# A change to a kernel

A Trainium2 kernel in raw Bass. Each change is traced through the code before it is run; then its result is given, and at the end why.

## The reference

~~~python
import numpy as np
import jax
import jax.numpy as jnp
def _softmax(x, axis=-1):
    return jax.nn.softmax(x, axis=axis)
def _gelu(x):
    return jax.nn.gelu(x, approximate=True)
def _silu(x):
    return jax.nn.silu(x)
def _sigmoid(x):
    return jax.nn.sigmoid(x)
def _layernorm(x, axis=-1, eps=1e-05):
    m = jnp.mean(x, axis=axis, keepdims=True)
    v = jnp.var(x, axis=axis, keepdims=True)
    return (x - m) / jnp.sqrt(v + eps)
def _scatter_add(tgt, idx, src, axis=0):
    return tgt.at[idx].add(src)
def _segment_sum(src, seg, n):
    return jax.ops.segment_sum(src, seg, n)
kernel_name = 'mk_macaron_d1_jaxref_r8_b4aebe'
def setup_inputs(seed: int=0):
    np.random.seed(seed)
    _w = jnp.asarray
    def _L0_attn_setup():
        import jax, jax.numpy as jnp
        import numpy as np
        EMBED_DIM = 128
        NUM_HEADS = 16
        HEAD_DIM = EMBED_DIM // NUM_HEADS
        FEATURE_EPS = 1e-06
        DEN_EPS = 1e-06
        key = jax.random.key(seed)
        k_x, k_qw, k_qb, k_ow, k_ob = jax.random.split(key, 5)
        b, l = (2, 256)
        x = jax.random.normal(k_x, (b, l, EMBED_DIM), dtype=jnp.float32)
        s = 1.0 / np.sqrt(EMBED_DIM)
        qkv_w = jax.random.uniform(k_qw, (3 * EMBED_DIM, EMBED_DIM), minval=-s, maxval=s, dtype=jnp.float32)
        qkv_b = jax.random.uniform(k_qb, (3 * EMBED_DIM,), minval=-s, maxval=s, dtype=jnp.float32)
        out_w = jax.random.uniform(k_ow, (EMBED_DIM, EMBED_DIM), minval=-s, maxval=s, dtype=jnp.float32)
        out_b = jax.random.uniform(k_ob, (EMBED_DIM,), minval=-s, maxval=s, dtype=jnp.float32)
        return {'x': x, 'qkv_w': qkv_w, 'qkv_b': qkv_b, 'out_w': out_w, 'out_b': out_b}
    _L0_attn_in = _L0_attn_setup()
    def _L0_ffn_setup():
        import jax, jax.numpy as jnp
        import numpy as np
        B, S, DIM = (4, 256, 128)
        INTER = int(int(DIM * 4) * 0.25)
        E = 32 - 1
        K = 4 - 1
        def _gelu(t):
            return jax.nn.gelu(t, approximate=False)
        key = jax.random.key(seed)
        ks = jax.random.split(key, 12)
        s = 0.02
        return {'x': jax.random.normal(ks[0], (B, S, DIM), jnp.float32), 'ws1': jax.random.normal(ks[1], (DIM, INTER), jnp.float32) * s, 'bs1': jnp.zeros((INTER,), jnp.float32), 'ws2': jax.random.normal(ks[2], (INTER, DIM), jnp.float32) * s, 'bs2': jnp.zeros((DIM,), jnp.float32), 'We1': jax.random.normal(ks[3], (E, DIM, INTER), jnp.float32) * s, 'Be1': jnp.zeros((E, INTER), jnp.float32), 'We2': jax.random.normal(ks[4], (E, INTER, DIM), jnp.float32) * s, 'Be2': jnp.zeros((E, DIM), jnp.float32), 'Wr': jax.random.normal(ks[5], (DIM, E), jnp.float32) * s, 'br': jnp.zeros((E,), jnp.float32)}
    _L0_ffn_in = _L0_ffn_setup()
    _d = {'L0_attn_x': _L0_attn_in['x'], 'L0_attn_qkv_w': _L0_attn_in['qkv_w'], 'L0_attn_qkv_b': _L0_attn_in['qkv_b'], 'L0_attn_out_w': _L0_attn_in['out_w'], 'L0_attn_out_b': _L0_attn_in['out_b'], 'L0_ffn_ws1': _L0_ffn_in['ws1'], 'L0_ffn_bs1': _L0_ffn_in['bs1'], 'L0_ffn_ws2': _L0_ffn_in['ws2'], 'L0_ffn_bs2': _L0_ffn_in['bs2'], 'L0_ffn_We1': _L0_ffn_in['We1'], 'L0_ffn_Be1': _L0_ffn_in['Be1'], 'L0_ffn_We2': _L0_ffn_in['We2'], 'L0_ffn_Be2': _L0_ffn_in['Be2'], 'L0_ffn_Wr': _L0_ffn_in['Wr'], 'L0_ffn_br': _L0_ffn_in['br']}
    _x0 = _d['L0_attn_x']
    _d['L0_attn_x'] = jax.random.normal(jax.random.fold_in(jax.random.key(seed), 1), (4, 1024, 128), dtype=_x0.dtype)
    del _x0
    return _d
def reference(L0_attn_x, L0_attn_qkv_w, L0_attn_qkv_b, L0_attn_out_w, L0_attn_out_b, L0_ffn_ws1, L0_ffn_bs1, L0_ffn_ws2, L0_ffn_bs2, L0_ffn_We1, L0_ffn_Be1, L0_ffn_We2, L0_ffn_Be2, L0_ffn_Wr, L0_ffn_br):
    def _L0_attn_ref(x, qkv_w, qkv_b, out_w, out_b):
        import jax, jax.numpy as jnp
        import numpy as np
        EMBED_DIM = 128
        NUM_HEADS = 16
        HEAD_DIM = EMBED_DIM // NUM_HEADS
        FEATURE_EPS = 1e-06
        DEN_EPS = 1e-06
        b, l, e = x.shape
        qkv = (x @ qkv_w.T + qkv_b).reshape(b, l, 3, NUM_HEADS, HEAD_DIM)
        qkv = jnp.transpose(qkv, (2, 0, 3, 1, 4))
        q, k, v = (qkv[0], qkv[1], qkv[2])
        q = jax.nn.relu(q) + FEATURE_EPS
        k = jax.nn.relu(k) + FEATURE_EPS
        kv = jnp.cumsum(jnp.einsum('bhld,bhle->bhlde', k, v), axis=2)
        k_cum = jnp.cumsum(k, axis=2)
        num = jnp.einsum('bhld,bhlde->bhle', q, kv)
        den = jnp.maximum(jnp.einsum('bhld,bhld->bhl', q, k_cum)[..., None], DEN_EPS)
        out = num / den
        out = jnp.transpose(out, (0, 2, 1, 3)).reshape(b, l, e)
        return out @ out_w.T + out_b
    def _L0_ffn_ref(x, ws1, bs1, ws2, bs2, We1, Be1, We2, Be2, Wr, br):
        import jax, jax.numpy as jnp
        import numpy as np
        B, S, DIM = (4, 256, 128)
        INTER = int(int(DIM * 4) * 0.25)
        E = 32 - 1
        K = 4 - 1
        def _gelu(t):
            return jax.nn.gelu(t, approximate=False)
        shared = _gelu(x @ ws1 + bs1) @ ws2 + bs2
        aff = jax.nn.softmax(x @ Wr + br, axis=-1)
        vals, idx = jax.lax.top_k(aff, K)
        gates = jnp.sum(jax.nn.one_hot(idx, E, dtype=x.dtype) * vals[..., None], axis=-2)
        gates_e = jnp.moveaxis(gates, -1, 0)
        def step(acc, p):
            W1, B1, W2, B2, g = p
            h = _gelu(x @ W1 + B1)
            return (acc + g[..., None] * (h @ W2 + B2), None)
        routed, _ = jax.lax.scan(step, jnp.zeros_like(x), (We1, Be1, We2, Be2, gates_e))
        return shared + routed + x
    x = L0_attn_x
    x = x + 0.5 * _L0_ffn_ref(_layernorm(x, axis=-1), L0_ffn_ws1, L0_ffn_bs1, L0_ffn_ws2, L0_ffn_bs2, L0_ffn_We1, L0_ffn_Be1, L0_ffn_We2, L0_ffn_Be2, L0_ffn_Wr, L0_ffn_br)
    x = x + _L0_attn_ref(_layernorm(x, axis=-1), L0_attn_qkv_w, L0_attn_qkv_b, L0_attn_out_w, L0_attn_out_b)
    x = x + 0.5 * _L0_ffn_ref(_layernorm(x, axis=-1), L0_ffn_ws1, L0_ffn_bs1, L0_ffn_ws2, L0_ffn_bs2, L0_ffn_We1, L0_ffn_Be1, L0_ffn_We2, L0_ffn_Be2, L0_ffn_Wr, L0_ffn_br)
    return x
_drawn_inputs = setup_inputs
def setup_inputs(seed=0):
    import zlib
    import numpy as np
    out = dict(_drawn_inputs(seed))
    spreads = {'L0_ffn_bs1': (0.0, 0.8),
     'L0_ffn_bs2': (0.0, 0.1),
     'L0_ffn_Be1': (0.0, 0.8),
     'L0_ffn_Be2': (0.0, 0.8),
     'L0_ffn_br': (0.0, 0.8)}
    factors = {'L0_ffn_ws1': 3.602,
     'L0_ffn_ws2': 3.236,
     'L0_ffn_We1': 8.0,
     'L0_ffn_We2': 8.0,
     'L0_ffn_Wr': 8.0}
    for name, (base, spread) in spreads.items():
        noise = np.random.default_rng([zlib.crc32(name.encode()), seed]).standard_normal(out[name].shape)
        drawn = base * np.exp(spread * noise) if base else spread * noise
        out[name] = jnp.asarray(drawn.astype(out[name].dtype))
    for name, factor in factors.items():
        out[name] = (out[name] * factor).astype(out[name].dtype)
    return out
~~~

## The kernel

This version passes the check below. Parts that the changes do not touch are left out, as marked.

~~~python
from contextlib import ExitStack
import concourse.bass as bass
from concourse import mybir
F32 = mybir.dt.float32
BF16 = mybir.dt.bfloat16
I32 = mybir.dt.int32
U32 = mybir.dt.uint32
ALU = mybir.AluOpType
ACT = mybir.ActivationFunctionType
AXX = mybir.AxisListType.X
P = 128
LN_EPS = 1e-5
# ... lines 13 to 15 left out
def macaron_kernel(nc, x_in, qkv_w, qkv_b, out_w, out_b, ws1, bs1, ws2, bs2,
                   we1, be1, we2, be2, wr, br, out):
    BATCH, SEQ, D = x_in.shape
    E, _, F = we1.shape
    TOPK = 3
    HEADS, HD = 16, D // 16
    HA = HD + 1
    TILES = BATCH * SEQ // P
    GROUPS = 2
# ... lines 25 to 30 stand in the diff
    CHUNKS = SLOT_TILES // CH
    RING = 4
    RP = 32
# ... lines 34 to 39 stand in the diff
        rows = [nc.dram_tensor(f"{name}{g}", [SLOT_TILES * P, D], F32, kind="Internal").ap() for g in range(GROUPS)]
        return rows, [r.rearrange("(c u p) d -> p c u d", u=CH, p=P) for r in rows]
    xs_rows, xs_chunks = scratch("xs_rows")
    ys_rows, ys_chunks = scratch("ys_rows")
    with ExitStack() as ctx:
        def sb(name, shape, dt=F32):
# ... lines 46 to 48 left out
        bank = [ctx.enter_context(nc.psum_tensor(f"bank{i}", [P, 512], F32)) for i in range(8)]
        experts = sb("experts", [P, E, W_COLS])
        be1_rows = sb("be1_rows", [E, F])
        be2_aug = sb("be2_aug", [P, 4, D])
        wr_sb = sb("wr_sb", [P, E])
        br_all = sb("br_all", [P, E])
        ws1_sb = sb("ws1_sb", [P, F])
        ws2_sb = sb("ws2_sb", [P, D])
        bs1_col = sb("bs1_col", [P, 1])
        attn_wT = sb("attn_wT", [P, 4, D])
        bias_parts = sb("bias_parts", [1, 3, 4 * D], BF16)
        bias3 = sb("bias3", [3, 4 * D], BF16)
        ident = sb("ident", [P, P])
        tri = sb("tri", [P, P])
        before = sb("before", [P, P], BF16)
        ones = sb("ones", [P, P], BF16)
        head_mask = sb("head_mask", [P, HEADS, HA])
# ... lines 66 to 68 left out
        xn = sb("xn", [P, TILES, D])
        xnT = sb("xnT", [P, GT * P])
        sharedT = sb("sharedT", [P, GT * P])
# ... lines 72 to 86 left out
        top_idf = sb("top_idf", [P, GT, TOPK], BF16)
        one_hot = sb("one_hot", [P, GT, TOPK, E], BF16)
        hot_slots = sb("hot_slots", [P, GT, TOPK, E])
# ... lines 90 to 92 left out
        gatesT = sb("gatesT", [P, QUADS, P])
        half_gate = sb("half_gate", [P, TILES, TOPK])
# ... lines 95 to 98 left out
        run_base = sb("run_base", [P, E])
        zero_row = sb("zero_row", [P, E])
        slot_of = sb("slot_of", [P, GT, E])
        slot_f = sb("slot_f", [P, GT, TOPK])
        slots = sb("slots", [P, TILES, TOPK], U32)
        ended = sb("ended", [P, E])
        tile_expert = sb("tile_expert", [P, 1])
        expert_tab = sb("expert_tab", [1, GROUPS * P], I32)
        y_tok = sb("y_tok", [P, TILES, TOPK, D])
        y_flat = y_tok[:].rearrange("p t k d -> p (t k d)")
        attn_rows = y_flat[:, 0:4 * D].rearrange("p (c d) -> p c d", d=D)
        bias_row = y_flat[0:1, 4 * D:8 * D]
        bias_part = y_flat[0:1, 8 * D:12 * D]
# ... lines 112 to 117 left out
        xaT = sharedT[:, 0:2 * 4 * P].rearrange("p (b n) -> p b n", b=2)
        xa = sharedT[:, 2 * 4 * P:3 * 4 * P].rearrange("p (t d) -> p t d", d=D)
        qk_relu = sb("qk_relu", [P, 2 * D])
        qk = sb("qk", [P, 2, 2 * D])
        v_aug = sb("v_aug", [P, 2, HEADS, HA])
        kv = w_ring[:].rearrange("p r u w -> p (r u w)")[:, 0:2 * HEADS * HA * HD].rearrange(
            "p (b h e d) -> p b h e d", b=2, e=HA, d=HD)
        weighed = hot_slots[:].rearrange("p t k e -> p (t k e)")[:, 0:HEADS * HA * HD].rearrange(
            "p (h e d) -> p h e d", e=HA, d=HD)
        num_den = sb("num_den", [P, HEADS, HA])
# ... lines 128 to 131 left out
        state = sb("state", [P, HEADS * HA])
        x_loaded = [sem(f"x_loaded{g}") for g in range(GROUPS)]
# ... lines 134 to 136 left out
        bias_split = sem("bias_split")
        bias_loaded = sem("bias_loaded")
        zeros_made = sem("zeros_made")
        slots_zeroed = [sem(f"slots_zeroed{g}") for g in range(GROUPS)]
# ... lines 141 to 155 left out
        slots_ready = sem("slots_ready")
        tile_expert_ready = sem("tile_expert_ready")
        expert_row_done = sem("expert_row_done")
        shared_h_done = sem("shared_h_done")
        sharedT_ready = sem("sharedT_ready")
# ... lines 161 to 163 left out
        shared_out_read = sem("shared_out_read")
        router_done = sem("router_done")
        xs_scattered = [sem(f"xs_scattered{g}") for g in range(GROUPS)]
# ... lines 167 to 186 left out
        sums_done = sem("sums_done")
        sums_read = sem("sums_read")
# ... lines 189 to 204 left out
        def chunk_steps(eng, q, step):
            first = q * CHUNKS
            for c in range(2):
                step(first + c, 0, c == 0, False)
            loops = (CHUNKS - 2) // RING - 1
            with eng.Fori(0, loops) as i:
                for c in range(RING):
                    step(first + 2 + c, i, False, False)
            for c in range(2 + RING * loops, CHUNKS):
                step(first + c, 0, False, c == CHUNKS - 1)
        def of_chunk(chunks, c, i):
            if isinstance(i, int):
                return chunks[:, c + RING * i, :, :]
            return chunks[:, bass.ds(i * RING + c, 1), :, :].rearrange("p c u d -> p (c u) d")
        def wait_chunks(eng, semaphore, n, i, each=1):
            if isinstance(i, int):
                if n + RING * i > 0:
                    eng.wait_ge(semaphore, each * (n + RING * i))
            else:
                eng.wait_ge(semaphore, i * (RING * each) + each * n)
        DVE_OUTERS = 6
# ... lines 226 to 232 stand in the diff
                              ).then_inc(kv_ready if n % GT < DVE_OUTERS else kv_ready_pool, 1)
        def wait_outer(eng, n):
            g, t = n // GT, n % GT
            if t < DVE_OUTERS:
                eng.wait_ge(kv_ready, g * DVE_OUTERS + t + 1)
            else:
                eng.wait_ge(kv_ready_pool, g * (GT - DVE_OUTERS) + t - DVE_OUTERS + 1)
        block = ctx.enter_context(nc.Block())
        @block.sync
        def _(sp):
            def load(dst, src, done):
                sp.dma_start(dst, src).then_inc(done, 16)
            def zero_slots(g):
                sp.dma_start(xs_rows[g].rearrange("(t p) d -> p t d", p=P),
                             zeros.unsqueeze(1).broadcast_to([P, SLOT_TILES, D])).then_inc(slots_zeroed[g], 16)
            load(x[:, 0:GT, :], x_tok[:, 0:GT, :], x_loaded[0])
            load(wr_sb[:], wr, router_w_loaded)
            load(br_all[:], br.unsqueeze(0).broadcast_to([P, E]), router_w_loaded)
            load(ws1_sb[:], ws1, router_w_loaded)
            load(ws2_sb[:], ws2, router_w_loaded)
            load(bs1_col[:], bs1.unsqueeze(1), router_w_loaded)
# ... lines 254 to 256 left out
            load(bias_row[:, 0:3 * D], qkv_b.unsqueeze(0), attn_w_loaded)
            load(bias_row[:, 3 * D:4 * D], out_b.unsqueeze(0), attn_w_loaded)
            sp.wait_ge(zeros_made, 2)
            for j in range(4):
                load(be2_aug[RP * j:RP * j + E, j, :], be2, router_w_loaded)
                load(be2_aug[RP * j + E:RP * j + RP, j, :], bs2.unsqueeze(0), router_w_loaded)
# ... lines 263 to 267 left out
            sp.wait_ge(bias_split, 1)
            load(bias3[:], bias_parts[:], bias_loaded)
            def load_slots(q):
                g = q % GROUPS
                sp.wait_ge(xs_scattered[g], 16 * GT * TOPK * (q // GROUPS + 1))
# ... lines 273 to 283 left out
            for q in range(2 * GROUPS):
# ... lines 285 to 290 left out
        def _(pool):
            pool.memset(be2_aug[:], 0.0).then_inc(zeros_made, 1)
            pool.memset(zeros, 0.0).then_inc(zeros_made, 1)
            made = [0]
            def link(ins):
                made[0] += 1
                ins.then_inc(pool_step, 1)
                pool.wait_ge(pool_step, made[0])
            pool.memset(ident[:], 0.0)
            pool.memset(tri[:], 1.0)
# ... lines 301 to 307 left out
            link(pool.iota(row_id[:], [[1, 1]], base=0, channel_multiplier=1, allow_small_or_imprecise_dtypes=True))
            pool.affine_select(out=ident[:], in_=ident[:], compare_op=ALU.not_equal, fill=1.0, base=0,
                               pattern=[[-1, P]], channel_multiplier=1)
            pool.affine_select(out=tri[:], in_=tri[:], compare_op=ALU.is_ge, fill=0.0, base=0,
                               pattern=[[1, P]], channel_multiplier=-1)
            pool.affine_select(out=before[:], in_=before[:], compare_op=ALU.is_ge, fill=0.0, base=-1,
                               pattern=[[1, P]], channel_multiplier=-1)
            link(pool.affine_select(out=head_mask[:], in_=head_mask[:], compare_op=ALU.is_ge, fill=0.0, base=0,
                                    pattern=[[-HD, HEADS], [0, HA]], channel_multiplier=1))
            pool.affine_select(out=head_mask[:], in_=head_mask[:], compare_op=ALU.is_ge, fill=0.0, base=HD - 1,
                               pattern=[[HD, HEADS], [0, HA]], channel_multiplier=-1).then_inc(consts_made, 1)
# ... lines 319 to 329 stand in the diff
                    pool.wait_ge(ys_stored[r], 16 * n)
                for j in range(QUADS):
                    n = q * QUADS + j
                    if n >= 2:
                        pool.wait_ge(y_gathered[n % 2], 16 * 4 * TOPK * (n // 2))
                    for t in range(g * GT + 4 * j, g * GT + 4 * j + 4):
                        for k in range(TOPK):
                            pool.indirect_dma_start(y_tok[:, t, k, :], None, ys_rows[g],
                                                    bass.IndirectOffsetOnAxis(slots[:, t, k:k + 1], 0)
# ... lines 339 to 343 left out
            for g in range(GROUPS):
                for t in range(DVE_OUTERS, GT):
                    outer(pool, g * GT + t)
                scatter(GROUPS + g)
# ... lines 348 to 350 left out
        def _(act):
# ... lines 352 to 355 left out
            def route(q):
                g = q % GROUPS
                act.wait_ge(group_norm_ready, q + 1)
                if q >= GROUPS:
                    act.wait_ge(xs_scattered[g], 16 * GT * TOPK * (q // GROUPS))
                for j in range(1, QUADS, 2):
                    for t in range(4 * j, 4 * j + 4):
                        ins = act.activation(xn[:, g * GT + t, :], x[:, g * GT + t, :], ACT.Identity,
                                             bias=group_norm[8][:, t:t + 1], scale=group_norm[3][:, t:t + 1])
                    ins.then_inc(xn_ready_act, 1)
                for j in range(QUADS):
                    act.wait_ge(xn_transposed, q * QUADS + j + 1)
                    copy(xnT[:, 512 * j:512 * j + 512], bank[j % 2][:]).then_inc(xnT_ready, 1)
                act.wait_ge(exp_asked, q + 1)
# ... lines 370 to 376 stand in the diff
            def run_experts(q):
                g = q % GROUPS
                def store(C, i):
                    wait_chunks(act, ys_ready, C + 1, i)
                    act.dma_start(of_chunk(ys_chunks[g], C - q * CHUNKS, i), ys_out[:, C % RING, :, :]
                                  ).then_inc(ys_stored[C % RING], 16)
# ... lines 383 to 390 left out
                def step(C, i, head, tail):
                    wait_chunks(act, h_done, C + 1, i)
                    wait_chunks(act, y_done, C - 1, i)
                    for u in range(CH):
                        ins = act.activation(hT[:, C % 2, u * P:(u + 1) * P], bank[2 + C % 2][:, u * P:(u + 1) * P],
                                             ACT.Gelu, bias=w_ring[:, C % RING, u, 2 * F:2 * F + 1])
# ... lines 397 to 406 left out
            def attend(g):
                first = g * GT
                def normed(j):
                    n = g * QUADS + j
# ... lines 411 to 413 left out
                    for i in range(4):
                        ins = act.activation(xa[:, i, :], x[:, first + 4 * j + i, :], ACT.Identity,
                                             bias=shift4[:, i:i + 1], scale=rstd4[:, i:i + 1])
                    ins.then_inc(xa_ready, 1)
                def turned(j):
                    n = g * QUADS + j
                    act.wait_ge(xa_transposed, n + 1)
                    copy(xaT[:, n % 2, :], bank[0][:]).then_inc(xaT_ready, 1)
                def features(t):
# ... lines 423 to 429 stand in the diff
                         bank[1][:, 2 * D:3 * D].rearrange("p (h e) -> p h e", h=HEADS))
                    act.wait_ge(relu_done, n + 1)
                    act.activation(qk[:, n % 2, :], qk_relu[:], ACT.Copy, bias=FEATURE_EPS
                                   ).then_inc(features_ready, 1)
                def transposed(t):
                    n = g * (GT + 1) + t
# ... lines 436 to 439 left out
                def attended(t):
                    act.wait_ge(projected, first + t + 1)
                    copy(x[:, first + t, :], bank[7][:, 2 * P:3 * P]).then_inc(x_attended, 1)
                act.wait_ge(shared_out_done, QUADS * (GROUPS + g))
# ... lines 444 to 457 left out
            for layer in range(2):
# ... lines 459 to 463 left out
                if layer == 0:
                    for g in range(GROUPS):
                        attend(g)
                        route(GROUPS + g)
        @block.tensor
        def _(pe):
# ... lines 470 to 476 left out
            def route(q):
                g = q % GROUPS
                for j in range(QUADS):
                    pe.wait_ge(xn_ready_act if j % 2 else xn_ready, q * QUADS // 2 + j // 2 + 1)
                    if q * QUADS + j >= 2:
                        pe.wait_ge(xnT_ready, q * QUADS + j - 1)
                    for i in range(4):
                        ins = pe.transpose(bank[j % 2][:, i * P:(i + 1) * P], xn[:, g * GT + 4 * j + i, :], ident[:])
                    ins.then_inc(xn_transposed, 1)
                for t in range(GT):
                    if t % 4 == 0:
                        pe.wait_ge(xnT_ready, q * QUADS + t // 4 + 1)
                    ins = pe.matmul(bank[6][:, t * RP:t * RP + E], xnT[:, t * P:(t + 1) * P], wr_sb[:],
                                    start=True, stop=True)
# ... lines 491 to 501 stand in the diff
                ins.then_inc(counts_done, 1)
                pe.matmul(bank[7][:, 0:GT * E], before[:], chosen[:].rearrange("p t e -> p (t e)"),
                          start=True, stop=False, skip_group_check=True)
                for s in range(1, GT):
                    ins = pe.matmul(bank[7][:, s * E:GT * E], ones[:], chosen[:, 0:GT - s, :].rearrange("p t e -> p (t e)"),
                              start=False, stop=s == GT - 1, skip_group_check=True)
                ins.then_inc(ranks_done, 1)
                pe.wait_ge(gates_ready, q + 1)
                for j in range(QUADS):
                    ins = pe.transpose(bank[0][:, j * P:(j + 1) * P],
                                       gates[:, 4 * j:4 * j + 4, :].rearrange("p t e -> p (t e)"), ident[:])
                ins.then_inc(gates_transposed, 1)
                pe.wait_ge(tile_expert_ready, q + 1)
                pe.matmul(bank[6][0:1, P:2 * P], tile_expert[:], ident[:], start=True, stop=True
# ... lines 516 to 530 stand in the diff
                def transposes(C, i):
                    r = C % RING
                    pe.wait_ge(xs_loaded[r], 16 * (C // RING + 1) + (i * 16 if not isinstance(i, int) else 0))
                    wait_chunks(pe, xsT_ready, C - 1, i)
                    for u in range(CH):
                        ins = pe.transpose(bank[C % 2][:, u * P:(u + 1) * P], xs_in[:, r, u, :], ident[:])
# ... lines 537 to 561 left out
            def attend(g):
                first = g * GT
                burst0 = g * (GT + 1)
                def quad(j):
                    n = g * QUADS + j
# ... lines 567 to 572 left out
                def project(t):
                    n = first + t
                    if t % 4 == 0:
                        pe.wait_ge(xaT_ready, n // 4 + 1)
                    if n >= 1:
                        pe.wait_ge(features_ready, n)
                    o = bank[1][:, 0:3 * D]
                    pe.matmul(o, xaT[:, (n // 4) % 2, (t % 4) * P:(t % 4 + 1) * P],
                              attn_wT[:, 0:3, :].rearrange("p c d -> p (c d)"), start=True, stop=False)
                    pe.matmul(o, ones[0:3, :], bias3[:, 0:3 * D], start=False, stop=True).then_inc(qkv_done, 1)
# ... lines 583 to 595 stand in the diff
                              v_aug[:, n % 2, :, :].rearrange("p h e -> p (h e)"), start=t % BT == 0,
                              stop=True, skip_group_check=True).then_inc(state_done, 1)
                def burst(t):
                    n = burst0 + t
                    if t > 0:
                        pe.wait_ge(attn_o_ready, first + t)
                    if n >= 1:
                        pe.wait_ge(x_attended, first + max(t - 1, 0))
                        pe.wait_ge(q_oT_ready, n)
                    if t < GT:
                        pe.wait_ge(features_ready, first + t + 1)
                        ins = pe.transpose(bank[7][:, 0:P], qk[:, (first + t) % 2, 0:D], ident[:])
# ... lines 608 to 613 stand in the diff
                        pe.wait_ge(state_ready, done)
                        if done > 1:
                            pe.wait_ge(carried_read, done - 1)
                        pe.matmul(bank[6][:, 0:HEADS * HA], q_oT[:, 0, :], state[:], start=True, stop=True
                                  ).then_inc(carried_done, 1)
                    if t > 0:
                        o = bank[7][:, 2 * P:3 * P]
                        pe.matmul(o, q_oT[:, 1, :], attn_wT[:, 3, :], start=True, stop=False)
# ... lines 622 to 627 stand in the diff
                project(1)
                running_sums(0)
                project(2)
                for t in range(GT):
                    if t % 4 == 1 and t + 3 < GT:
                        quad(t // 4 + 1)
# ... lines 634 to 641 stand in the diff
                    route(1)
                run_experts(2 * layer)
                run_experts(2 * layer + 1)
                if layer == 0:
                    for g in range(GROUPS):
                        attend(g)
                        route(GROUPS + g)
        @block.vector
        def _(dve):
            steps = [0]
            def link(ins):
                steps[0] += 1
                ins.then_inc(dve_step, 1)
                dve.wait_ge(dve_step, steps[0])
            NORM_STAGES = 17
            def norm_stage(k, first, n, bufs):
                m, v, r, a, b, bits, f, sh = (buf[:] for buf in bufs[1:])
                s, y0 = bufs[0][:], bits.bitcast(F32)
                if k == 0:
                    for t in range(n):
                        ins = dve.bn_stats(s[:, t, :], x[:, first + t, :])
                elif k == 1:
                    dve.tensor_tensor(a, s[:, :, 1], s[:, :, 4], ALU.subtract)
                    dve.tensor_tensor(b, s[:, :, 2], s[:, :, 5], ALU.add)
                    ins = dve.tensor_tensor(r, s[:, :, 1], s[:, :, 4], ALU.add)
                elif k == 2:
                    dve.tensor_scalar(m, r, 0.5, None, ALU.mult)
                    dve.tensor_scalar(v, b, 1.0 / D, LN_EPS, ALU.mult, ALU.add)
                    ins = dve.scalar_tensor_tensor(out=f, in0=a, scalar=0.25, in1=a,
                                                   op0=ALU.mult, op1=ALU.mult)
                elif k == 3:
                    ins = dve.tensor_tensor(v, v, f, ALU.add)
# ... lines 674 to 677 left out
                elif k == 6:
                    ins = dve.tensor_scalar(bits, f, -1.0, float(RSQRT_SEED), ALU.mult, ALU.add)
                elif k < 16:
                    y = y0 if k < 10 else r
                    if (k - 7) % 3 == 0:
                        ins = dve.tensor_tensor(a, y, y, ALU.mult)
                    elif (k - 7) % 3 == 1:
                        ins = dve.scalar_tensor_tensor(out=b, in0=a, scalar=-0.5, in1=v, op0=ALU.mult, op1=ALU.mult)
                    else:
                        ins = dve.scalar_tensor_tensor(out=r, in0=b, scalar=1.5, in1=y, op0=ALU.add, op1=ALU.mult)
                else:
                    ins = dve.scalar_tensor_tensor(out=sh, in0=m, scalar=-1.0, in1=r,
                                                   op0=ALU.mult, op1=ALU.mult)
                return ins
            def norm_stats(q):
                for k in range(NORM_STAGES):
                    ins = norm_stage(k, (q % GROUPS) * GT, GT, group_norm)
# ... lines 695 to 697 left out
                    else:
                        link(ins)
            def over_tiles(a):
                return a.unsqueeze(1).broadcast_to([P, GT, E])
            def group_stats(q):
                g = q % GROUPS
                if q < GROUPS:
# ... lines 705 to 707 left out
                if q > 0:
                    dve.wait_ge(xn_ready_act, QUADS // 2 * q)
                norm_stats(q)
            def route(q):
                g = q % GROUPS
                first = g * GT
                if q != 1:
                    group_stats(q)
                if q >= GROUPS:
                    dve.wait_ge(xs_scattered[g], 16 * GT * TOPK * (q // GROUPS))
                for j in range(0, QUADS, 2):
                    for t in range(4 * j, 4 * j + 4):
                        ins = dve.tensor_scalar(xn[:, first + t, :], x[:, first + t, :], group_norm[1][:, t:t + 1],
                                                group_norm[3][:, t:t + 1], ALU.subtract, ALU.mult)
                    ins.then_inc(xn_ready, 1)
                dve.wait_ge(xn_ready, QUADS // 2 * (q + 1))
                dve.wait_ge(xn_ready_act, QUADS // 2 * (q + 1))
                xg = x[:, first:first + GT, :]
                link(dve.scalar_tensor_tensor(out=xg, in0=xn[:, first:first + GT, :], scalar=0.5, in1=xg,
                                              op0=ALU.mult, op1=ALU.add))
                if q == 0:
                    group_stats(1)
                if q == GROUPS:
                    for k in range(QUAD_STAGES):
                        quad_stage(1, 0, k)
                if q == 0:
# ... lines 734 to 747 stand in the diff
                link(dve.tensor_tensor(lg, bank[6][:].rearrange("p (t e) -> p t e", e=RP)[:, :, 0:E],
                                       over_tiles(br_all[:]), ALU.add))
                link(dve.tensor_reduce(row_max[:], lg, AXX, ALU.max))
                dve.tensor_tensor(lg, lg, row_max[:].unsqueeze(2).broadcast_to([P, GT, E]), ALU.subtract
                                  ).then_inc(exp_asked, 1)
                dve.wait_ge(exp_done, q + 1)
                link(dve.tensor_reduce(row_sum[:], pr, AXX, ALU.add))
                link(dve.reciprocal(row_sum[:], row_sum[:]))
                link(dve.tensor_tensor(pr, pr, row_sum[:].unsqueeze(2).broadcast_to([P, GT, E]), ALU.mult))
                for t in range(GT):
                    ins = dve.max(top[:, t, :], probs[:, t, 0:E])
                link(ins)
                for t in range(GT):
                    ins = dve.max_index(top_id[:, t, :], top[:, t, :], probs[:, t, 0:E])
                link(dve.tensor_scalar(half_gate[:, first:first + GT, :], top[:, :, 0:TOPK], 0.5, None, ALU.mult))
                link(dve.tensor_copy(top_idf[:], top_id[:, :, 0:TOPK]))
                link(dve.tensor_tensor(one_hot[:], top_idf[:].unsqueeze(3).broadcast_to([P, GT, TOPK, E]),
                                       expert_ids[:].unsqueeze(1).unsqueeze(1).broadcast_to([P, GT, TOPK, E]),
                                       ALU.is_equal))
                link(dve.tensor_tensor(chosen_a[:], one_hot[:, :, 0, :], one_hot[:, :, 1, :], ALU.add))
                dve.tensor_tensor(chosen[:], chosen_a[:], one_hot[:, :, 2, :], ALU.add).then_inc(chosen_ready, 1)
                dve.wait_ge(chosen_ready, q + 1)
                dve.tensor_tensor(gates[:, :, 0:E], pr, chosen[:], ALU.mult).then_inc(gates_ready, 1)
                dve.wait_ge(counts_done, q + 1)
                link(dve.tensor_scalar(count_i[:], bank[6][:, 0:E], float(P - 1), None, ALU.add))
                link(dve.tensor_scalar(count_t[:], count_i[:], 7, None, ALU.logical_shift_right))
                link(dve.tensor_copy(run_tiles[:], count_t[:]))
                link(dve.tensor_tensor_scan(run_end[:], run_tiles[:], zero_row[:], 0.0, ALU.add, ALU.add))
                dve.tensor_scalar(ended[:], run_end[:], row_id[:, 0:1], None, ALU.is_le)
                link(dve.tensor_tensor(run_base[:], run_end[:], run_tiles[:], ALU.subtract))
                link(dve.tensor_reduce(tile_expert[:], ended[:], AXX, ALU.add))
                dve.tensor_scalar(tile_expert[:], tile_expert[:], float(E - 1), None, ALU.min
# ... lines 780 to 801 stand in the diff
                    at = g * P + c * CH
                    at = slice(at, at + n * CH) if isinstance(i, int) else bass.ds(i * (RING * CH) + at, n * CH)
                    _, ids = nc.values_load_multi_w_load_instructions(
                        expert_tab[0:1, at], engines=(mybir.EngineType.DVE,), min_val=0, max_val=E - 1,
                        skip_runtime_bounds_check_because="the table's values are capped at E - 1")
                    return {c + k: ids[k * CH:(k + 1) * CH] for k in range(n)}
                def weights(C, i):
                    wait_chunks(dve, y_done, C - RING + 1, i)
                    for u, e in enumerate(ids[C - q * CHUNKS]):
                        ins = dve.tensor_copy(w_ring[:, C % RING, u:u + 1, :], experts[:, bass.ds(e, 1), :])
# ... lines 812 to 834 left out
            def add_choice(q, j, k):
                n = q * QUADS + j
                if k == 0:
                    dve.wait_ge(y_gathered[n % 2], 16 * 4 * TOPK * (n // 2 + 1))
                first = (q % GROUPS) * GT + 4 * j
                for t in range(first, first + 4):
                    ins = dve.scalar_tensor_tensor(out=x[:, t, :], in0=y_tok[:, t, k, :],
                                                   scalar=half_gate[:, t, k:k + 1], in1=x[:, t, :],
                                                   op0=ALU.mult, op1=ALU.add)
                return ins
            QUAD_STAGES = TOPK + NORM_STAGES
# ... lines 846 to 850 left out
            def quad_stage(g, j, k):
                n = g * QUADS + j
                if k > 0:
                    dve.wait_ge(dve_step, quad_step[0])
                if k < TOPK:
                    ins = add_choice(g, j, k)
                else:
                    ins = norm_stage(k - TOPK, g * GT + 4 * j, 4, quad_norm)
# ... lines 859 to 865 left out
            def attend(g):
                first = g * GT
                def gap(t, k):
                    if t == 0:
                        for i in range(4 * k, 4 * k + 4):
                            quad_stage(g, 1, i)
                    elif t <= GT - 8 + 4:
                        j = (t + 3) // 4 + 1
                        if j < QUADS:
# ... lines 875 to 889 stand in the diff
                    if t % BT:
                        dve.wait_ge(carried_done, n - n // BT)
                        nd = num_den[:].rearrange("p h e -> p (h e)")
                        ins = dve.tensor_tensor(nd, nd, bank[6][:, 0:HEADS * HA], ALU.add)
                        ins.then_inc(carried_read, 1)
                        gap(t, 3)
# ... lines 896 to 898 left out
                    guarded = mark(dve.tensor_scalar(den[:], num_den[:, :, HD], DEN_EPS, None, ALU.max))
# ... lines 900 to 902 left out
                    if t % BT != BT - 1:
                        dve.wait_ge(state_done, n + 1)
                        dve.tensor_tensor(state[:], bank[5][:, 0:HEADS * HA],
                                          head_mask[:].rearrange("p h e -> p (h e)"), ALU.mult
# ... lines 907 to 910 left out
                    dve.tensor_tensor(attn_o[:].rearrange("p (h e) -> p h e", h=HEADS), num_den[:, :, 0:HD],
                                      den_inv[:].unsqueeze(2).broadcast_to([P, HEADS, HD]), ALU.mult
                                      ).then_inc(attn_o_ready, 1)
                outer(dve, first)
                for t in range(GT):
                    if t + 1 < DVE_OUTERS:
                        outer(dve, first + t + 1)
                    gap(t, 0)
                    apply(t)
            for layer in range(2):
# ... lines 921 to 926 stand in the diff
                    if layer == 0:
                        attend(g)
                        route(GROUPS + g)
                    else:
                        for j in range(QUADS):
                            for k in range(TOPK - 1):
                                link(add_choice(GROUPS + g, j, k))
                            add_choice(GROUPS + g, j, TOPK - 1).then_inc(x_final, 1)
# ... lines 935 to 953 left out
~~~

## The check

Each version is built for the chip and then run in the instruction-level simulator with its race detector on. The run must end, and the outputs must be finite and agree with the reference within bounds. A version can fail by a data race, a semaphore race, a deadlock, NaN or inf, wrong values, a read of memory that it has not written, or a refusal by the build. The simulator fills memory that was never written with NaN and refuses most reads of bytes that still belong to an earlier tile.

## Change 1, to the kernel above

~~~diff
--- before.py
+++ after.py
@@ -25,6 +25,7 @@
     GT = TILES // GROUPS
     BT = SEQ // P
     QUADS = GT // 4
+    SLOT_PARTS = [(0, 4), (4, GT)]
     PAIRS = GT * P * TOPK
     SLOT_TILES = PAIRS // P - 1 + E
     CH = 3
@@ -34,6 +35,7 @@
     W_COLS = 2 * F + 1
     assert D == P and F == P and SLOT_TILES % CH == 0 and (CHUNKS - 2) % RING == 0
     HEAD_CUTS = [(0, 6), (6, 11), (11, 16)]
+    CUTS = len(HEAD_CUTS)
     x_tok = x_in.rearrange("b (t p) d -> p (b t) d", p=P)
     out_tok = out.rearrange("b (t p) d -> p (b t) d", p=P)
     def scratch(name):
@@ -226,7 +228,7 @@
         def outer(eng, n):
             eng.wait_ge(features_ready, n + 1)
             if n >= 2:
-                eng.wait_ge(sums_done, n - 1)
+                eng.wait_ge(sums_done, CUTS * (n - 1))
             k = qk[:, n % 2, D:2 * D].rearrange("p (h d) -> p h d", h=HEADS)
             eng.tensor_tensor(kv[:, n % 2, :, :, :], k.unsqueeze(2).broadcast_to([P, HEADS, HA, HD]),
                               v_aug[:, n % 2, :, :].unsqueeze(3).broadcast_to([P, HEADS, HA, HD]), ALU.mult
@@ -319,11 +321,12 @@
             def scatter(q):
                 g = q % GROUPS
                 pool.wait_ge(slots_zeroed[g], 16)
-                pool.wait_ge(slots_ready, q + 1)
-                for t in range(g * GT, (g + 1) * GT):
-                    for k in range(TOPK):
-                        pool.indirect_dma_start(xs_rows[g], bass.IndirectOffsetOnAxis(slots[:, t, k:k + 1], 0),
-                                                xn[:, t, :], None).then_inc(xs_scattered[g], 16)
+                for i, (a, b) in enumerate(SLOT_PARTS):
+                    pool.wait_ge(slots_ready, len(SLOT_PARTS) * q + i + 1)
+                    for t in range(g * GT + a, g * GT + b):
+                        for k in range(TOPK):
+                            pool.indirect_dma_start(xs_rows[g], bass.IndirectOffsetOnAxis(slots[:, t, k:k + 1], 0),
+                                                    xn[:, t, :], None).then_inc(xs_scattered[g], 16)
             def gather(q):
                 g = q % GROUPS
                 for r, n in enumerate(stored_before((q + 1) * CHUNKS)):
@@ -370,7 +373,7 @@
                 act.activation(probs[:, :, 0:E], logits[:, :, 0:E], ACT.Exp).then_inc(exp_done, 1)
                 for j in range(QUADS):
                     act.wait_ge(shared_h_done, q * QUADS + j + 1)
-                    act.activation(sharedT[:, 512 * j:512 * j + 512], bank[2 + j % 2][:], ACT.Gelu,
+                    act.activation(sharedT[:, 512 * j:512 * j + 512], bank[j % 2][:], ACT.Gelu,
                                    bias=bs1_col[:]).then_inc(sharedT_ready, 1)
                 act.wait_ge(gates_transposed, q + 1)
                 copy(gatesT[:].rearrange("p j t -> p (j t)"), bank[0][:]).then_inc(gatesT_ready, 1)
@@ -423,7 +426,7 @@
                     n = first + t
                     act.wait_ge(qkv_done, n + 1)
                     if n >= 2:
-                        act.wait_ge(sums_read, n - 1)
+                        act.wait_ge(sums_read, CUTS * (n - 1))
                         act.wait_ge(state_done, n - 1)
                     act.activation(qk_relu[:], bank[1][:, 0:2 * D], ACT.Relu).then_inc(relu_done, 1)
                     copy(v_aug[:, n % 2, :, 0:HD],
@@ -491,11 +494,25 @@
                 ins.then_inc(logits_done, 1)
                 if q == 0:
                     pe.wait_ge(consts_made, 3)
+                def shared_h(j):
+                    if j >= 2:
+                        pe.wait_ge(sharedT_ready, q * QUADS + j - 1)
+                    pe.matmul(bank[j % 2][:], ws1_sb[:], xnT[:, 512 * j:512 * j + 512],
+                              start=True, stop=True).then_inc(shared_h_done, 1)
+                def shared_out(j):
+                    pe.wait_ge(sharedT_ready, q * QUADS + j + 1)
+                    for i in range(4):
+                        t = 4 * j + i
+                        pe.matmul(bank[2 + j][:, i * P:(i + 1) * P], sharedT[:, t * P:(t + 1) * P], ws2_sb[:],
+                                  start=True, stop=False, skip_group_check=True)
+                shared_h(0)
+                shared_h(1)
+                if q > 0:
+                    pe.wait_ge(shared_out_read, q * QUADS)
                 for j in range(QUADS):
-                    if q * QUADS + j >= 2:
-                        pe.wait_ge(sharedT_ready, q * QUADS + j - 1)
-                    pe.matmul(bank[2 + j % 2][:], ws1_sb[:], xnT[:, 512 * j:512 * j + 512],
-                              start=True, stop=True).then_inc(shared_h_done, 1)
+                    if j + 2 < QUADS:
+                        shared_h(j + 2)
+                    shared_out(j)
                 pe.wait_ge(chosen_ready, q + 1)
                 for t in range(GT):
                     ins = pe.matmul(bank[6][:, 0:E], ones[:], chosen[:, t, :], start=t == 0, stop=t == GT - 1)
@@ -516,15 +533,9 @@
                           ).then_inc(expert_row_done, 1)
                 pe.wait_ge(gatesT_ready, q + 1)
                 for j in range(QUADS):
-                    pe.wait_ge(sharedT_ready, q * QUADS + j + 1)
-                    if q * QUADS + j >= 2:
-                        pe.wait_ge(shared_out_read, q * QUADS + j - 1)
                     for i in range(4):
-                        o = bank[4 + j % 2][:, i * P:(i + 1) * P]
-                        t = 4 * j + i
-                        pe.matmul(o, sharedT[:, t * P:(t + 1) * P], ws2_sb[:], start=True, stop=False)
-                        ins = pe.matmul(o, gatesT[:, j, :], be2_aug[:, i, :],
-                                        start=False, stop=True)
+                        ins = pe.matmul(bank[2 + j][:, i * P:(i + 1) * P], gatesT[:, j, :], be2_aug[:, i, :],
+                                        start=False, stop=True, skip_group_check=True)
                     ins.then_inc(shared_out_done, 1)
             def run_experts(q):
                 pe.wait_ge(router_done, 2 * (q // 2 + 1))
@@ -583,13 +594,12 @@
                 def running_sums(t):
                     n = first + t
                     wait_outer(pe, n)
-                    if n >= 1:
-                        pe.wait_ge(sums_read, n)
                     for c, (a, b) in enumerate(HEAD_CUTS):
-                        ins = pe.matmul(bank[2 + c][:, 0:(b - a) * HA * HD], tri[:],
-                                        kv[:, n % 2, a:b, :, :].rearrange("p h e d -> p (h e d)"),
-                                        start=True, stop=True)
-                    ins.then_inc(sums_done, 1)
+                        if n >= 1:
+                            pe.wait_ge(sums_read, CUTS * (n - 1) + c + 1)
+                        pe.matmul(bank[2 + c][:, 0:(b - a) * HA * HD], tri[:],
+                                  kv[:, n % 2, a:b, :, :].rearrange("p h e d -> p (h e d)"),
+                                  start=True, stop=True).then_inc(sums_done, 1)
                     if n >= 1:
                         pe.wait_ge(state_ready, n - n // BT)
                     pe.matmul(bank[5][:, 0:HEADS * HA], qk[:, n % 2, D:2 * D],
@@ -608,6 +618,8 @@
                     if t > 0:
                         ins = pe.transpose(bank[7][:, P:2 * P], attn_o[:], ident[:])
                     ins.then_inc(q_o_transposed, 1)
+                    if 1 <= t < GT - 2:
+                        project(t + 2)
                     pe.wait_ge(q_oT_ready, n + 1)
                     if t % BT and t < GT:
                         done = (first + t) - (first + t) // BT
@@ -622,6 +634,7 @@
                         pe.matmul(o, ones[0:3, :], bias3[:, 3 * D:4 * D], start=False, stop=False)
                         pe.matmul(o, ident[:], x[:, first + t - 1, :], start=False, stop=True).then_inc(projected, 1)
                 pe.wait_ge(bias_loaded, 16)
+                pe.wait_ge(slots_ready, len(SLOT_PARTS) * (GROUPS + g))
                 quad(0)
                 project(0)
                 burst(0)
@@ -634,8 +647,6 @@
                     if t + 1 < GT:
                         running_sums(t + 1)
                     burst(t + 1)
-                    if t + 3 < GT:
-                        project(t + 3)
             for layer in range(2):
                 if layer == 0:
                     route(0)
@@ -734,14 +745,6 @@
                     dve.wait_ge(w_transposed, 1)
                     dve.wait_ge(attn_w_loaded, 16 * N_ATTN_W)
                     dve.tensor_copy(experts[:, :, 2 * F], bank[3][:, 0:E]).then_inc(consts_made, 1)
-                    for k in range(3):
-                        ins = dve.tensor_copy(bias_parts[:, k, :], bias_row[:])
-                        if k == 2:
-                            break
-                        link(ins)
-                        link(dve.tensor_copy(bias_part[:], bias_parts[:, k, :]))
-                        link(dve.tensor_tensor(bias_row[:], bias_row[:], bias_part[:], ALU.subtract))
-                    ins.then_inc(bias_split, 1)
                     dve.wait_ge(router_w_loaded, 16 * N_ROUTER_W)
                 lg, pr = logits[:, :, 0:E], probs[:, :, 0:E]
                 dve.wait_ge(logits_done, q + 1)
@@ -780,22 +783,33 @@
                                   ).then_inc(tile_expert_ready, 1)
                 link(dve.tensor_scalar(run_base[:], run_base[:], float(P), None, ALU.mult))
                 dve.wait_ge(ranks_done, q + 1)
-                link(dve.tensor_tensor(slot_of[:], bank[7][:, 0:GT * E].rearrange("p (t e) -> p t e", e=E),
-                                       over_tiles(run_base[:]), ALU.add))
-                link(dve.tensor_tensor(hot_slots[:], one_hot[:],
-                                       slot_of[:].unsqueeze(2).broadcast_to([P, GT, TOPK, E]), ALU.mult))
-                link(dve.tensor_reduce(slot_f[:], hot_slots[:], AXX, ALU.add))
-                dve.tensor_copy(slots[:, first:first + GT, :], slot_f[:]).then_inc(slots_ready, 1)
+                for a, b in SLOT_PARTS:
+                    link(dve.tensor_tensor(slot_of[:, a:b, :],
+                                           bank[7][:, a * E:b * E].rearrange("p (t e) -> p t e", e=E),
+                                           run_base[:].unsqueeze(1).broadcast_to([P, b - a, E]), ALU.add))
+                    link(dve.tensor_tensor(hot_slots[:, a:b, :, :], one_hot[:, a:b, :, :],
+                                           slot_of[:, a:b, :].unsqueeze(2).broadcast_to([P, b - a, TOPK, E]),
+                                           ALU.mult))
+                    link(dve.tensor_reduce(slot_f[:, a:b, :], hot_slots[:, a:b, :, :], AXX, ALU.add))
+                    dve.tensor_copy(slots[:, first + a:first + b, :], slot_f[:, a:b, :]).then_inc(slots_ready, 1)
                 dve.wait_ge(expert_row_done, q + 1)
                 link(dve.tensor_copy(expert_tab[0:1, g * P:g * P + P], bank[6][0:1, P:2 * P]))
                 for j in range(QUADS):
                     dve.wait_ge(shared_out_done, q * QUADS + j + 1)
                     xq = x[:, first + 4 * j:first + 4 * j + 4, :].rearrange("p t d -> p (t d)")
-                    dve.scalar_tensor_tensor(out=xq, in0=bank[4 + j % 2][:], scalar=0.5, in1=xq,
+                    dve.scalar_tensor_tensor(out=xq, in0=bank[2 + j][:], scalar=0.5, in1=xq,
                                              op0=ALU.mult, op1=ALU.add).then_inc(shared_out_read, 1)
                 dve.wait_ge(shared_out_read, QUADS * (q + 1))
                 dve.tensor_copy(scratch_col[:], row_max[:, 0:1]).then_inc(router_done, 1)
                 dve.wait_ge(router_done, q + 1)
+            def split_biases():
+                for k in range(3):
+                    ins = dve.tensor_copy(bias_parts[:, k, :], bias_row[:])
+                    if k < 2:
+                        link(ins)
+                        link(dve.tensor_copy(bias_part[:], bias_parts[:, k, :]))
+                        link(dve.tensor_tensor(bias_row[:], bias_row[:], bias_part[:], ALU.subtract))
+                ins.then_inc(bias_split, 1)
             def run_experts(q):
                 g = q % GROUPS
                 def expert_ids_of(c, n, i):
@@ -875,15 +889,15 @@
                             quad_stage(g, j, 5 * ((t + 3) % 4) + k)
                 def apply(t):
                     n = first + t
-                    dve.wait_ge(sums_done, n + 1)
                     qh = qk[:, n % 2, 0:D].rearrange("p (h d) -> p h d", h=HEADS)
                     for c, (a, b) in enumerate(HEAD_CUTS):
                         s = bank[2 + c][:, 0:(b - a) * HA * HD].rearrange("p (h e d) -> p h e d", e=HA, d=HD)
-                        ins = dve.tensor_tensor(weighed[:, a:b, :, :], s,
-                                                qh[:, a:b, :].unsqueeze(2).broadcast_to([P, b - a, HA, HD]), ALU.mult)
-                    ins.then_inc(sums_read, 1)
+                        dve.wait_ge(sums_done, CUTS * n + c + 1)
+                        dve.tensor_tensor(weighed[:, a:b, :, :], s,
+                                          qh[:, a:b, :].unsqueeze(2).broadcast_to([P, b - a, HA, HD]), ALU.mult
+                                          ).then_inc(sums_read, 1)
                     gap(t, 1)
-                    dve.wait_ge(sums_read, n + 1)
+                    dve.wait_ge(sums_read, CUTS * (n + 1))
                     summed = mark(dve.tensor_reduce(num_den[:], weighed[:], AXX, ALU.add))
                     gap(t, 2)
                     dve.wait_ge(dve_step, summed)
@@ -921,6 +935,7 @@
                 if layer == 0:
                     route(0)
                     route(1)
+                    split_biases()
                 run_experts(2 * layer)
                 run_experts(2 * layer + 1)
                 for g in range(GROUPS):
~~~

### Trace

**Step 1, the hunks in order.**
- `SLOT_PARTS = [(0, 4), (4, GT)]` and `CUTS = 3` are new.
- `outer` waits `sums_done` at `CUTS * (n - 1)`.
- `scatter` waits on `slots_ready` twice per q.
- The ACT Gelu reads `bank[j % 2]`, not `bank[2 + j % 2]`.
- `features` waits `sums_read` at `CUTS * (n - 1)`.
- PE `route`: `shared_h` writes banks 0/1. `shared_out` writes banks 2..5 early, with `start=True, stop=False`. The gate matmuls come later with `start=False`.
- `running_sums` waits and increments per cut.
- `burst` takes over `project(t + 2)`, and the loop's `project(t + 3)` goes. `attend` gains a wait on `slots_ready`.
- DVE: the bias split moves behind `route(1)`, the slot computation is cut in two, the shared output is read from `bank[2 + j]`, and `apply` works per cut.

Sizes: TILES = 32, GT = 16, QUADS = 4, BT = 8, E = 31.

**Step 2, counts of sums_done and sums_read.** Each is incremented three times per tile, once per cut.
- Tile n = 2: `outer` needs `sums_done` 3, so tile 0's three matmuls have read `kv[0]`. `features` needs `sums_read` 3, tile 0.
- `running_sums(n=1)`, c = 0 waits `sums_read` 1, so cut 0 of tile 0 has been read from bank 2. c = 2 waits 3.
- n = 16, c = 0 waits 46 = 3·15 + 1, tile 15's cut 0.
- `apply` at n waits 3n + c + 1 and then 3(n + 1).

One engine increments each semaphore, in order. The numbers agree.

**Step 3, slots_ready.** After q it stands at 2(q + 1). `scatter` waits 2q + 1, then 2q + 2. Part 0 covers tiles 0..3 of the group, and `slots[:, first + a:first + b, :]` writes exactly those before the first increment. Within the DVE chain each dependent step is linked, and part 1 touches other slices. In `attend`, PE waits 4 for g = 0 and 6 for g = 1. Routes 0, 1 and then 2 precede these in DVE's order, so both are reachable. The waits close.

**Step 4, banks 0 and 1 in route.** Could `shared_h(0)` overwrite a transposed quad that ACT still has to copy? The logits loop waits `xnT_ready` up to q·4 + 4, so all four copies are done. `shared_h(2)` waits `sharedT_ready` q·4 + 1, and `shared_h(3)` waits q·4 + 2. The gates transposes into `bank[0]` follow `shared_out(3)`, which waits q·4 + 4. The next route's transposes follow `pe.wait_ge(gatesT_ready, q + 1)`. No collision is left there.

**Step 5, who still reads banks 2..5 when shared_out writes them.**
- q = 0: bank 3 holds be1's transpose, which DVE copies before its `consts_made` increment. PE waits `consts_made` 3. Setup uses of banks 4 and 5, if any, are in left-out lines.
- q = 1: `pe.wait_ge(shared_out_read, 4)` covers all four quads.
- q = 2: PE's `route` waits `xn_ready` 5, from a DVE instruction behind all of `attend(0)`'s reads of banks 2..5.
- `attend(1)`: `running_sums(0)` waits `kv_ready` 7, from an outer product that DVE issues after `route(2)`, whose end waits `shared_out_read` 12.
- `run_experts` waits `router_done`, which DVE increments after all its bank reads.

**Step 6, the written bits in banks 2..5.** `shared_out(0)` issues four matmuls on bank 2, each with `start=True, stop=False`, at columns 0:128, 128:256, 256:384 and 384:512, on all 128 partitions. The Trainium skill's PSUM page says that such a first matmul clears the bits over the whole 2 KiB bank on the quadrants written, then sets them only for its own columns. By hand for q = 0, j = 0:
- i = 0: bits set on 0:128.
- i = 1: whole bank cleared, bits set on 128:256. Columns 0:128 keep data but lose bits.
- i = 2: only 256:384 set.
- i = 3: only 384:512 set.

Later comes `pe.matmul(bank[2 + j][:, i * P:(i + 1) * P], gatesT[:, j, :], be2_aug[:, i, :], start=False, stop=True, skip_group_check=True)`. For i = 0 the bits are clear, so the gate product overwrites `sharedT @ ws2`. The same holds for i = 1 and 2. Only i = 3 accumulates.

**Step 7, does anything restore the bits or ask for that overwrite?** Between the two loops PE writes banks 6, 7 and 0, never 2..5. Other engines do not change the bits. The removed code put both matmuls of one i next to each other, so each sum was finished before the next i cleared the bank. `skip_group_check=True` only silences a check. It also means that the open groups are not refused. So 12 of 16 tiles in every route lose the shared expert's second product.

**Step 8, is the loss large enough?** ws2 entries have scale 0.02·3.236 ≈ 0.065 over 128 hidden units of order 0.5 or more. Each lost element is then some tenths, halved into x, in both FFN layers. The values stay finite: the overwriting product is `gates` times `be2` plus `bs2`. That is an ordinary visible error.

**Step 9, the bias split.** SP waits `bias_split` 1 before loading `bias3`, then goes on to `load_slots`. DVE reaches `split_biases` after `route(1)`, and `route(1)` waits on no scatter, since `q >= GROUPS` is false. The second x load has to precede the wait already, because `group_stats(1)` ran before the old split. `bias_row` lies in `y_tok`, which `gather` fills only after stores that depend on DVE's weights, behind the split. PE waits `bias_loaded`. No cycle or overwrite shows.

**Step 10, project inside burst.** `burst(t)` now calls `project(t + 2)`, waiting `features_ready` first + t + 2, before issuing `projected`. For t = 1 that needs `features(2)`. If ACT issued `attended(0)` ahead of `features(2)`, this would lock. ACT's order is in left-out lines 444 to 457, so nothing is concluded. `transposed(t)` is fed, as `q_o_transposed` is incremented first. The set of tiles projected is unchanged: 3..15 from t = 1..13.

**Step 11, weighing.** The counts, the bank hand-overs and the bias move hold in the printed lines. The unseen ACT order leaves a possible deadlock. The loss of partial sums in step 6 is certain on every schedule and raises no error of its own, so the forecast is a run that ends with finite outputs disagreeing with the reference.

Verdict before the run: it gives wrong values (chance of passing: 8 in 100).

### Result

The version gave wrong values.

~~~text
output 0 (4, 1024, 128): relative error 2.395e-01 (under 2e-2 is asked for); farthest at (0, 664, 40): -0.054464299231767654 for -3.7715580463409424
~~~

## Trying a fix

Step 6 found it: each `start=True` in `shared_out` clears the bits of the other columns of `bank[2 + j]`, so the gate matmul overwrites three of four partial sums. That fits the finite relative error 2.395e-01 at (0, 664, 40). Only `i == 0` may start the bank.

~~~diff
--- before.py
+++ after.py
@@ -505,5 +505,5 @@
                         t = 4 * j + i
                         pe.matmul(bank[2 + j][:, i * P:(i + 1) * P], sharedT[:, t * P:(t + 1) * P], ws2_sb[:],
-                                  start=True, stop=False, skip_group_check=True)
+                                  start=i == 0, stop=False, skip_group_check=True)
                 shared_h(0)
                 shared_h(1)
~~~

The matmul of `i == 0` clears the whole bank on all partitions. The other three find clear bits in disjoint columns, overwrite stale data and set their bits, so all four gate matmuls add. No other matmul enters banks 2 to 5 in between. Counts, waits and space stay the same. The first run ended without a reported race or deadlock, so the remaining risk is a second numerical fault hidden under the first. Chance of passing: 93 in 100.

The patched version passed the check.

The patched version passed, so `start=i == 0` cures the fault in the simulator; it was not run on a chip. The patch adds no wait and gives up nothing: `shared_out` still issues its matmuls early into banks 2 to 5, and the cuts per head group and the split of the slots stay. No other printed place shows the slip. The hunks passed together, so none is proven alone.

## Why change 1 failed

The rule is on the Trainium skill's PSUM page: a first matmul clears the written bits of the whole 2 KiB bank on the quadrants it writes, but not the data. Before the change the two matmuls of one `i` were adjacent, so each sum was complete before the next clear. The page measured such a loss on trn2 with no error raised, so a chip would give wrong numbers too.

The trace in hindsight. Step 6 decided it, by following the bits of bank 2 through four `start=True` matmuls, and step 7 ruled out anything that restores them. Step 8's "some tenths" is an estimate of the direct loss, not of the final error. Step 5 left setup uses of banks 4 and 5 open, and step 10 left ACT's order open, since those lines are left out. The patched version keeps both places unchanged, so its pass settles them for the simulator: no deadlock and no race was reported there.

To carry over. When a change splits an accumulation so that several column groups of one PSUM bank stay open together, trace the written bits through every `start=True` in that bank and quadrant. While the groups are open together, only the first matmul issued there may carry it, and the groups must use disjoint columns. On trn2 the other way is a VectorE memset of the region to zero first, with no `start=True` on any of the matmuls.
